# A change to a kernel

A Trainium2 kernel in raw Bass for eight cores. Each change is traced through the code before it is run; then its result is given, and at the end why.

## The inputs

From the reference program:

~~~python
kernel_name = 'mk_prb_d1_jaxref_2048_a9c745'
~~~

The reference program's inputs, by name, type and shape, before any split over the cores:

~~~text
L0_attn_x: float32 [2, 8192, 2048]
L0_attn_Wq: float32 [2048, 2048]
L0_attn_bq: float32 [2048]
L0_attn_Wk: float32 [2048, 512]
L0_attn_bk: float32 [512]
L0_attn_Wv: float32 [2048, 512]
L0_attn_bv: float32 [512]
L0_attn_Wo: float32 [2048, 2048]
L0_attn_bo: float32 [2048]
L0_ffn_wq_gate: int32 [5632, 2048]
L0_ffn_s_gate: float32 [5632]
L0_ffn_wq_up: int32 [5632, 2048]
L0_ffn_s_up: float32 [5632]
L0_ffn_wq_down: int32 [2048, 5632]
L0_ffn_s_down: float32 [2048]
~~~

## The kernel

This version passes the check below. Parts that the changes do not touch are left out, as marked.

~~~python
import contextlib
import math
import numpy as np
import concourse.bass as bass
import concourse.mybir as mybir
from concourse.bass_utils import run_bass_kernel_spmd
F32 = mybir.dt.float32
BF16 = mybir.dt.bfloat16
I32 = mybir.dt.int32
U8 = mybir.dt.uint8
AF = mybir.ActivationFunctionType
ALU = mybir.AluOpType
AX = mybir.AxisListType
T = 8192
D = 2048
OWN = 2048
NCH = 16
NHT = 44
NDT = 16
EXPS = 1.0 / math.sqrt(128.0)
# ... lines 21 to 29 stand in the diff
UBASE = [0]
for _u in range(64):
    UBASE.append(UBASE[-1] + unit_pairs(_u))
NPAIR = UBASE[64]
def pair_of(n):
    U = 0
# ... lines 36 to 38 left out
PAIRS = [pair_of(_n) for _n in range(NPAIR)]
def pair_c0(n):
    U, i = PAIRS[n]
    return 64 * max(i - 8 * (U // 16), 0)
def acc_count(n):
    U, i = PAIRS[n]
    q = U // 16
    before = UBASE[U] - max(0, U - 16)
# ... lines 47 to 49 left out
class Plan:
    def __init__(self):
        self.pe, self.act, self.dve, self.pool, self.sp = [], [], [], [], []
        self.t = 0.0
        self.bank_free = {6: None, 7: None}
        self.next_bank = 6
        self.items = []
        self.item_end = []
        self.cast_key = []
    def step(self, dur, *job):
        self.pe.append(job)
        self.t += dur
    def on(self, engine, key, *job):
# ... lines 63 to 88 stand in the diff
    p = Plan()
    used = [None] * len(ITEMS)
    def item_done(n):
        used[n] = p.t
# ... lines 93 to 112 left out
    T_end = {}
    def transposes(tau):
        for half in range(2):
# ... lines 116 to 124 stand in the diff
        ht, up = gq.pop(0)
        g_part(ht, 0, up)
# ... lines 127 to 132 left out
    for r in range(NCH):
# ... lines 134 to 142 left out
        for t4 in range(4):
# ... lines 144 to 150 left out
            for _ in range(slots[t4]):
                next_g()
        p.on(p.pool, p.t + 1.0, "vst", r)
        if 3 <= r < 15:
# ... lines 155 to 185 stand in the diff
            _, kind, x = pend.pop(0)
            b = p.next_bank
            w = p.bank_free[b]
            if kind == "L":
# ... lines 190 to 197 stand in the diff
                p.on(p.dve, p.t + 0.1, "qnev", x, b)
                if x % 4 == 3:
                    push(p.t + 1.0, "C1", x // 4)
            elif kind == "C1":
                p.step(0.2, "C1", x, b, w)
                p.bank_free[b] = ("c1", x + 1)
                p.on(p.dve, p.t + 0.1, "c1", x, b)
                push(p.t + 4.5, "C2", x)
            elif kind == "C2":
                p.step(0.1, "C2", x, b, w)
                p.bank_free[b] = ("c2", x + 1)
                p.on(p.dve, p.t + 0.1, "c2", x, b)
    def push(t, kind, x):
        pend.append((t, kind, x))
        pend.sort()
    def bg_pieces(jobs):
        for kind, q, x in jobs:
            total = {"G": 16, "U": 16, "Q": 16, "D": 44, "O": 16}[kind]
            b, w = take_bank()
            j = {"G": NHT * q + x, "U": NHT * q + x, "Q": 16 * q + x, "D": 16 * q + x,
                 "O": 16 * q + x}[kind]
            for k0 in range(0, total, 4):
                p.step(4 * MM, kind, j, b, w if k0 == 0 else None, k0, k0 + 4)
                if kind == "D" and k0 == 20:
                    item_done(ITEM_AT[("D", q, x, 0)])
                if k0 + 4 < total:
                    yield True
                    if 8 <= k0 < total - 4:
                        smalls(True)
            if kind in "GU":
                end_g(j, b, kind == "U", ITEM_AT[("G", q, x, 0)])
            elif kind == "Q":
                item_done(ITEM_AT[("Q", q, x, 0)])
                p.bank_free[b] = ("qev", j + 1)
                p.on(p.act, p.t + 0.05, "qev", j, b)
                p.on(p.dve, p.t + 1.7, "qrope", j)
                if x % 4 == 3:
                    push(p.t + 2.5, "QN", j // 4)
                if x == 15 and q < 3:
                    p.on(p.sp, p.t + 5.0, "qtab", q + 1)
            else:
                last = ITEM_AT[(kind, q, x, 1 if kind == "D" else 0)]
                item_done(last)
                m = RES_AT[(kind, q, x)]
                p.bank_free[b] = ("res", m + 1)
                p.on(p.dve, p.t + 0.1, "rev", m, b)
                p.on(p.pool, p.t + 1.0, "rst", m)
                if m + 4 < len(RES):
                    p.on(p.sp, p.t + 4.0, "res", m + 4)
            if kind == "U" and x == NHT - 1 and q < 3:
                p.on(p.sp, p.t + 0.1, "xnT", q + 1)
            yield True
        yield False
# ... lines 251 to 263 stand in the diff
        p.step(MM * (2 * 512 - 2 * c0 - (32 if i >= 8 * (U // 16) else 0)) / 512, "AV", n)
        if n % 4 == 3:
            b = n // 4
            if b + 3 < NPAIR // 4:
                p.on(p.sp, p.t + 0.2, "kv", b + 3)
        if i == unit_pairs(U) - 1:
            push(p.t + 4.0, "L", U)
# ... lines 271 to 284 stand in the diff
        att_total = sum(4 * (512 - pair_c0(n)) / 512 for n in pairs) * MM
        reserve = 24.0
        bg = bg_pieces(jobs)
# ... lines 288 to 294 stand in the diff
        b0 = bg_done
        def fill(upto):
            nonlocal more, bg_done
            while more and bg_done < upto:
# ... lines 299 to 304 stand in the diff
            p.step(dur, "S", n)
            p.on(p.act, p.t + 0.05, "exp", n)
            U, i = PAIRS[n]
# ... lines 308 to 312 left out
                p.on(p.dve, p.t + 1.5, "uend", U)
# ... lines 314 to 319 stand in the diff
        for n in range(pairs[-1] - AV_LAG + 1, pairs[-1] + 1):
            fill(bg_done + 1.0)
# ... lines 322 to 342 stand in the diff
    def dram_in(name, shape, dt=F32):
        return nc.dram_tensor(name, shape, dt, kind="ExternalInput").ap()
    x_in = dram_in("x_perm", [T, D])
# ... lines 346 to 350 left out
    wgu_in = dram_in("wgu8", [128, NHT, 4096], U8)
# ... lines 352 to 355 left out
    outT = nc.dram_tensor("outT", [D, OWN], F32, kind="ExternalOutput").ap()
# ... lines 357 to 364 stand in the diff
    def put(name, shape, dt, nbytes):
        nonlocal pos
        ap = at(name, pos, shape, dt)
        pos += (nbytes + 31) & ~31
        return ap
    xnT = put("xnT", [128, 16 * 512], BF16, 16384)
    xnT3 = xnT.rearrange("p (a c) -> p a c", a=16)
    gu_off = pos
    guT = put("guT", [128, NHT * 512], BF16, 45056)
    gu3 = guT.rearrange("p (a c) -> p a c", a=NHT)
    wbf = [put(f"wbf{i}", [128, 4096], BF16, 8192) for i in range(3)]
    kb = put("kb", [128, 512], F32, 2048)
    t1 = put("t1", [128, 512], F32, 2048)
# ... lines 378 to 382 left out
    mask_f, ident_f = cst[:, 0:128], cst[:, 128:256]
# ... lines 384 to 386 left out
    ident_bf = put("ident_bf", [128, 128], BF16, 256)
# ... lines 388 to 397 left out
    nkr = put("nkr", [128, 4], F32, 16)
# ... lines 399 to 416 stand in the diff
    own = put("own", [128, 16 * 128], BF16, 4096)
    own3 = own.rearrange("p (a c) -> p a c", a=16)
    vst = [put(f"vst{i}", [128, 2048], BF16, 4096) for i in range(2)]
    vst4 = [v.rearrange("p (g t d) -> p g t d", g=4, t=4) for v in vst]
# ... lines 421 to 432 stand in the diff
    qT = [put(f"qT{i}", [128, 512], BF16, 1024) for i in range(QR)]
    fold = put("fold", [128, 512], F32, 2048)
    qtab = put("qtab_s", [128, 1024], F32, 4096)
    feat = [put(f"feat{i}", [128, 512], BF16, 1024) for i in range(QF)]
# ... lines 437 to 439 left out
    acc3 = acc.rearrange("p (e c) -> p e c", e=2)
# ... lines 441 to 448 stand in the diff
    BK = [P[:, 512 * i: 512 * (i + 1)] for i in range(8)]
# ... lines 450 to 460 left out
        kind, q, x, half = ITEMS[n]
# ... lines 462 to 468 left out
    with contextlib.ExitStack() as stack:
        def sem(name):
            return stack.enter_context(nc.semaphore(name))
        s_cst = sem("const_ld")
        s_ini = sem("dve_init")
        s_xl = [sem(f"x_ld{i}") for i in range(4)]
# ... lines 475 to 480 left out
        s_rs = sem("rstd")
        s_nm = sem("normalized")
# ... lines 483 to 498 left out
        s_nrun = sem("k_norm_running")
# ... lines 500 to 505 stand in the diff
        s_U = sem("up_mm")
# ... lines 507 to 521 left out
        s_qr = sem("q_rope")
# ... lines 523 to 537 left out
        s_hi = sem("sum_hi")
# ... lines 539 to 546 stand in the diff
                return
            kind, count = w
            if kind == "gu":
                e.wait_ge(s_gu, count)
            elif kind == "a":
                e.wait_ge(s_a, count)
            elif kind == "qev":
                e.wait_ge(s_qsq, count)
            elif kind == "res":
# ... lines 556 to 561 stand in the diff
                e.wait_ge(s_c1, count)
            elif kind == "c2":
                e.wait_ge(s_c2, count)
        def wait_item_read(e, n):
            kind, count = item_uses(n)
            if kind == "U":
                e.wait_ge(s_U, count)
            elif kind == "Q":
                e.wait_ge(s_Q, count)
            elif kind == "O":
                e.wait_ge(s_O, count)
            elif kind == "Dh":
# ... lines 574 to 586 stand in the diff
            e.dma_start(out=cst[:], in_=cst_in[:, :]).then_inc(s_cst, 16)
            for kind, n in SP_ORDER:
                if kind == "x":
                    if n < 4:
# ... lines 591 to 600 stand in the diff
                    e.dma_start(out=wkvf[n % 4][:], in_=wkv_in[n * 128:(n + 1) * 128, :]
                                ).then_inc(s_wkl[n % 4], 16)
                elif kind == "tab":
                    if n:
                        e.wait_ge(s_krt, 4 * n)
# ... lines 606 to 619 stand in the diff
                    elif wk == "Q":
                        src, dst = wq_in[:, x], rawf[n % 3][:]
                    else:
                        src, dst = wo_in[:, x], rawf[n % 3][:]
                    e.dma_start(out=dst, in_=src).then_inc(s_wl[n % 3], 16)
# ... lines 625 to 673 left out
            for i in range(4):
                e.wait_ge(s_rst[i], 16 * (len(RES) // 4))
        def gpsimd_program(e):
# ... lines 677 to 686 stand in the diff
                                        op1=ALU.mult).then_inc(s_nw, 1)
# ... lines 688 to 697 left out
                    e.tensor_scalar(out=rstd[k][:], in0=yy[k][:], scalar1=-1.0, scalar2=None,
                                    op0=ALU.mult).then_inc(s_rs, 1)
# ... lines 700 to 709 left out
                elif kind == "own":
# ... lines 711 to 716 left out
                                  ).then_inc(s_own, 1)
# ... lines 718 to 734 stand in the diff
                    dst = z_scr if rk == "D" else outT
                    e.dma_start(out=dst[dt * 128:(dt + 1) * 128, q * 512:(q + 1) * 512],
                                in_=res[n % 4][:]).then_inc(s_rst[n % 4], 16)
            for i in range(4):
                e.wait_ge(s_rst[i], 16 * (len(RES) // 4))
        def vector_program(e):
# ... lines 741 to 743 left out
            e.tensor_scalar(out=hsg[:], in0=sgs, scalar1=0.5, scalar2=None, op0=ALU.mult)
# ... lines 745 to 766 stand in the diff
                    bn.then_inc(s_bn, 1)
                    e.wait_ge(s_bn, n + 1)
                    e.bn_aggr(out=mv[k][:], in_=st[k][:]).then_inc(s_ag, 1)
                    e.wait_ge(s_ag, n + 1)
                    e.tensor_scalar(out=hv[k][:], in0=mv[k][:, 1:2], scalar1=LN_EPS, scalar2=0.5,
                                    op0=ALU.add, op1=ALU.mult).then_inc(s_hv, 1)
# ... lines 773 to 776 left out
                    e.tensor_scalar(out=yy[k].bitcast(I32), in0=sh[k][:], scalar1=-1.0,
                                    scalar2=RSQRT_MAGIC, op0=ALU.mult,
                                    op1=ALU.add).then_inc(s_y0, 1)
# ... lines 780 to 795 left out
                elif kind == "vev":
# ... lines 797 to 800 left out
                    e.tensor_tensor(out=vst4[r % 2][:, :, t4, :],
                                    in0=BK[2 + n % 2].rearrange("p (g d) -> p g d", g=4),
                                    in1=bvb.rearrange("p (g d) -> p g d", g=4),
                                    op=ALU.add).then_inc(s_ve, 1)
                elif kind == "nev":
# ... lines 806 to 813 left out
                    if n % 4 == 3:
                        e.tensor_copy(
                            out=nkq[n // 4].rearrange("p (g r) -> p g r", g=4),
                            in_=nkr.unsqueeze(2).to_broadcast([128, 4, 4]))
# ... lines 818 to 825 stand in the diff
                                      in_=src[:, 0:1024]).then_inc(s_cA, 1)
                    else:
                        w = 2048 if wk == "G" else 1408
                        e.tensor_scalar(out=wbf[n % 3][:, 0:w], in0=src[:, 0:w],
                                        scalar1=-128.0, scalar2=None,
                                        op0=ALU.add).then_inc(s_cA, 1)
                elif kind == "a":
# ... lines 833 to 835 left out
                    e.scalar_tensor_tensor(out=aa[:], in0=tt[:], scalar=1.0, in1=BK[job[2]],
                                           op0=ALU.add, op1=ALU.mult).then_inc(s_a, 1)
                elif kind == "gu":
# ... lines 839 to 846 stand in the diff
                                           scalar=gsc[:, ht:ht + 1], in1=aa[:],
                                           op0=ALU.mult, op1=ALU.mult).then_inc(s_gu, 1)
                elif kind == "qrope":
# ... lines 850 to 852 left out
                    if n:
# ... lines 854 to 859 stand in the diff
                    e.tensor_tensor(out=t2[64:128, :], in0=kb[0:64, :],
# ... lines 861 to 868 stand in the diff
                        e.wait_ge(s_S, UBASE[n - QR + 1])
                    e.tensor_tensor(out=qT[n % QR][:], in0=t1[:], in1=t2[:],
                                    op=ALU.add).then_inc(s_qr, 1)
# ... lines 872 to 930 left out
                elif kind == "acc":
# ... lines 932 to 949 left out
                    else:
                        e.tensor_tensor(out=acc3[:, :, c0:512], in0=acc3[:, :, c0:512],
                                        in1=pb3[n % 4][:, :, c0:512],
                                        op=ALU.add).then_inc(s_acc, 1)
                elif kind == "uend":
                    e.wait_ge(s_acc, acc_count(UBASE[n + 1] - 1))
                    e.tensor_tensor(out=fold[:], in0=acc[:, 0:512], in1=acc[:, 512:1024],
                                    op=ALU.add).then_inc(s_fold, 1)
# ... lines 958 to 962 left out
                    e.tensor_tensor(out=lo[:], in0=fold[:], in1=hi[:],
# ... lines 964 to 980 stand in the diff
                    if rk == "D":
                        e.wait_ge(s_D, 16 * q + dt + 1)
                        e.scalar_tensor_tensor(out=res[n % 4][:], in0=BK[job[2]],
                                               scalar=sds[:, dt:dt + 1], in1=res[n % 4][:],
                                               op0=ALU.mult, op1=ALU.add).then_inc(s_rev, 1)
                    else:
                        e.wait_ge(s_O, 16 * q + dt + 1)
                        e.scalar_tensor_tensor(out=res[n % 4][:], in0=BK[job[2]],
                                               scalar=bos[:, dt:dt + 1], in1=res[n % 4][:],
                                               op0=ALU.add, op1=ALU.add).then_inc(s_rev, 1)
        def scalar_program(e):
            e.wait_ge(s_ini, 2)
# ... lines 993 to 1005 stand in the diff
                    if tau < 4:
                        dst = xnT3[:, 8 * half:8 * half + 8, tau * 128:(tau + 1) * 128]
                    else:
                        r, jj = (tau - 4) // 4, (tau - 4) % 4
                        dst = xc3[:, 8 * half:8 * half + 8, jj * 128:(jj + 1) * 128]
                        if r == 0:
                            e.wait_ge(s_nm, 4)
# ... lines 1013 to 1018 left out
                elif kind == "wkvc":
                    e.wait_ge(s_wkl[n % 4], 16 * (n // 4 + 1))
                    e.copy(out=wkv3[:, n, :], in_=wkvf[n % 4][:]).then_inc(s_wkc, 1)
                elif kind == "kev":
# ... lines 1023 to 1027 left out
                    e.activation(out=kb[:], in_=bank, func=AF.Identity,
                                 bias=bks[:, g:g + 1]).then_inc(s_kb, 1)
                    if r:
                        e.wait_ge(s_N, r)
                    e.activation(out=sq[g][:], in_=bank, func=AF.Square,
                                 bias=bks[:, g:g + 1]).then_inc(s_ksq, 1)
# ... lines 1034 to 1041 stand in the diff
                               in_=src[:, 1024:2048]).then_inc(s_cB, 1)
                    else:
                        a, w = (2048, 4096) if wk == "G" else (1408, 2816)
                        e.activation(out=wbf[n % 3][:, a:w], in_=src[:, a:w],
                                     func=AF.Identity, bias=n128[:]).then_inc(s_cB, 1)
                elif kind == "tanh":
                    ht = n % NHT
# ... lines 1049 to 1051 left out
                    e.activation(out=tt[:], in_=BK[job[2]], func=AF.Tanh,
                                 scale=hsg[:, ht:ht + 1]).then_inc(s_tanh, 1)
# ... lines 1054 to 1087 left out
        def tensor_program(e):
            for job in PE_ORDER:
# ... lines 1090 to 1140 left out
                elif kind in "GU":
                    q, ht = n // NHT, n % NHT
                    _, _, b, w, k0, k1 = job
                    it = ITEM_AT[("G", q, ht, 0)]
# ... lines 1145 to 1158 stand in the diff
                                       lhsT=wbf[it % 3][:, wo_ + dt * 128:wo_ + (dt + 1) * 128],
# ... lines 1160 to 1162 left out
                elif kind == "Q":
                    q, h = n // 16, n % 16
                    _, _, b, w, k0, k1 = job
# ... lines 1166 to 1173 stand in the diff
                        qmm = e.matmul(out=BK[b], lhsT=wbf[it % 3][:, dt * 128:(dt + 1) * 128],
# ... lines 1175 to 1177 left out
                elif kind == "D":
                    q, dt = n // 16, n % 16
                    _, _, b, w, k0, k1 = job
                    if k0 == 0:
                        wait_bank(e, w)
                        if dt == 0:
                            e.wait_ge(s_gu, NHT * (q + 1))
                    for ht in range(k0, k1):
# ... lines 1186 to 1193 stand in the diff
                            dmm.then_inc(s_Dh, 1)
                        elif ht == 43:
                            dmm.then_inc(s_D, 1)
                elif kind == "O":
                    q, dt = n // 16, n % 16
                    _, _, b, w, k0, k1 = job
# ... lines 1200 to 1207 stand in the diff
                        omm = e.matmul(out=BK[b], lhsT=wbf[it % 3][:, ft * 128:(ft + 1) * 128],
                                       rhs=feat[(16 * q + ft) % QF][:], start=(ft == 0),
# ... lines 1210 to 1212 left out
                elif kind == "QN":
                    _, _, b, w = job
# ... lines 1215 to 1277 left out
                elif kind == "L":
                    _, _, b, w = job
                    wait_bank(e, w)
                    e.wait_ge(s_lo, n + 1)
                    for t4 in range(4):
                        e.matmul(out=BK[b][:, t4:t4 + 1], lhsT=hi[:, t4 * 128:(t4 + 1) * 128],
                                 rhs=ones_bf[:, 0:1], start=True, stop=False)
                        lmm = e.matmul(out=BK[b][:, t4:t4 + 1],
# ... lines 1286 to 1291 stand in the diff
        blk.vector(vector_program)
# ... lines 1293 to 1314 left out
    wk = np.asarray(L0_attn_Wk, dtype=np.float32)
# ... lines 1316 to 1374 left out
~~~

## The check

Each version is built for the chip and then run in the instruction-level simulator with its race detector on. The run must end, and the outputs must be finite and agree with the reference within bounds. A version can fail by a data race, a semaphore race, a deadlock, NaN or inf, wrong values, a read of memory that it has not written, or a refusal by the build. The simulator fills memory that was never written with NaN and refuses most reads of bytes that still belong to an earlier tile. The race detector takes semaphore waits and drains, with what follows from them, as order. Queue order serves between TensorE's matmuls and transposes, except in the row-tile case below; on another engine it does not order a compute instruction's write after an earlier compute instruction's read, whatever the distance. It also counts as data races, when nothing orders them, two engines on one PSUM bank and 32-partition quadrant, reads included; two matmuls from different row tiles of one tiling mode into one bank and quadrant; and two Pool instructions in which different Q7 cores both read or both write the same 16 partitions, the cores being counted from each operand's start partition. A wait on an engine's compute instruction covers its earlier compute instructions. Most reads of SBUF or PSUM bytes last written under another tensor's name are refused, padding included.

## Change 1, to the kernel above

~~~diff
--- before.py
+++ after.py
@@ -21,9 +21,9 @@
 LN_EPS = 1e-5
 RSQRT_MAGIC = float(0x5F3759DF - 0x400000)
 NPRE = 10
-NPOST = 6
+NPOST = 16
 QR = 18
-QF = 17
+QF = 20
 MM = 0.222
 def unit_pairs(U):
     return 8 * (U // 16) + 8
@@ -63,26 +63,60 @@
         engine.append((key, len(engine), job))
     def sorted(self, engine):
         return [job for _, _, job in sorted(engine, key=lambda x: (x[0], x[1]))]
+def late_jobs():
+    gs = [(k, 0, ht) for ht in range(NHT) for k in ("G", "U")][2 * NHT - NPOST:]
+    qs = [("Q", 0, h) for h in range(16)]
+    jobs = []
+    for k in range(16):
+        jobs.append(gs[k])
+        jobs.append(qs[k])
+    return jobs
+def quarter_jobs(q):
+    jobs = []
+    gs = [(k, q, ht) for ht in range(NHT) for k in ("G", "U")]
+    if q:
+        for dt in range(NDT):
+            jobs += [("O", q - 1, dt), gs[dt]]
+        jobs += gs[NDT:]
+    qs = [("Q", q + 1, h) for h in range(16)] if q < 3 else []
+    for dt in range(NDT):
+        jobs.append(("D", q, dt))
+        if dt < 13:
+            jobs += qs[dt:dt + 1]
+        elif dt == 13:
+            jobs += qs[13:]
+    return jobs
 def weight_items():
-    items = [("G", 0, ht, 0) for ht in range(NHT)]
-    items += [("Q", 0, h, 0) for h in range(16)]
+    def items_of(jobs):
+        found = []
+        for kind, q, x in jobs:
+            if kind == "D":
+                found += [("D", q, x, 0), ("D", q, x, 1)]
+            elif kind != "U":
+                found.append((kind, q, x, 0))
+        return found
+    first = [(k, 0, ht) for ht in range(NHT) for k in ("G", "U")][:2 * NHT - NPOST]
+    items = items_of(first) + items_of(late_jobs())
     for q in range(4):
-        if q:
-            items += [("O", q - 1, dt, 0) for dt in range(NDT)]
-            items += [("G", q, ht, 0) for ht in range(NHT)]
-        for dt in range(NDT):
-            if dt == 13 and q < 3:
-                items += [("Q", q + 1, h, 0) for h in range(16)]
-            items += [("D", q, dt, half) for half in range(2)]
-    items += [("O", 3, dt, 0) for dt in range(NDT)]
-    return items
+        items += items_of(quarter_jobs(q))
+    return items + [("O", 3, dt, 0) for dt in range(NDT)]
 ITEMS = weight_items()
 ITEM_AT = {it: n for n, it in enumerate(ITEMS)}
+NEARLY = (2 * NHT - NPOST) // 2
+def plain(n):
+    kind, q, _, _ = ITEMS[n]
+    return kind in "QO" and q > 0
+def copied(n):
+    kind, q, _, _ = ITEMS[n]
+    return kind in "QO" and q == 0
+NCAST = [0]
+NCOPY = [0]
+for _n in range(len(ITEMS)):
+    NCAST.append(NCAST[-1] + (0 if plain(_n) else 1))
+    NCOPY.append(NCOPY[-1] + (1 if copied(_n) else 0))
 RES = []
 for _q in range(4):
-    if _q:
-        RES += [("O", _q - 1, _dt) for _dt in range(NDT)]
-    RES += [("D", _q, _dt) for _dt in range(NDT)]
+    RES += [job for job in quarter_jobs(_q) if job[0] in "DO"]
 RES += [("O", 3, _dt) for _dt in range(NDT)]
 RES_AT = {it: m for m, it in enumerate(RES)}
 def make_plan():
@@ -116,9 +150,8 @@
             p.step(8 * 0.06, "T", tau, half)
             p.on(p.act, p.t + 0.1, "te", 2 * tau + half)
         T_end[tau] = p.t
-    p.t = 14.0
     for tau in range(4):
-        p.t = 14.0 + 3.5 * tau
+        p.t = 17.5 + 4.2 * tau
         transposes(tau)
     gq = [(ht, up) for ht in range(NHT) for up in (0, 1)]
     def next_g():
@@ -155,31 +188,24 @@
             p.on(p.pool, p.t + 1.2, "own", r + 1)
         if r + 1 < NCH:
             p.on(p.sp, p.t - 24.0, "tab", r + 1)
-    p.on(p.sp, 10.0, "tab", 0)
+    p.on(p.sp, 41.0, "tab", 0)
     kv_end = p.t
-    while gq:
-        next_g()
     norm_key = {}
     for tau in range(68):
         norm_key[tau] = max(T_end[tau] - 6.0, T_end[tau - 2] + 0.3 if tau >= 2 else 0.0)
         if tau < 4:
             norm_key[tau] = T_end[tau] - 1.5
+    for tau in range(68):
         nk = norm_key[tau]
+        before = norm_key.get(tau - (4 if tau < 7 else 3), -20.0)
+        sk = 7.5 + 3.9 * tau if tau < 4 else max(nk - 13.0, before + 8.0)
+        p.on(p.dve, sk, "stat", tau)
+        p.on(p.pool, sk + 3.8, "newt", tau)
         p.on(p.act, nk, "norm", tau)
-        p.on(p.pool, nk - 3.0, "newt", tau)
-        p.on(p.dve, nk - 6.4, "stat", tau)
-        if tau < 4:
-            p.on(p.sp, -10.0 + 0.1 * tau, "x", tau)
-        else:
-            p.on(p.sp, norm_key[tau - 4 if tau < 6 else tau - 2] + 0.2, "x", tau)
+        p.on(p.sp, -10.0 + 0.1 * tau if tau < 4 else before + 0.2, "x", tau)
     for i in range(16):
-        p.on(p.sp, 1.0 + 0.5 * i if i < 4 else 15.0 + 1.5 * i, "wkvl", i)
-        p.on(p.act, 13.0 + 1.5 * i, "wkvc", i)
-    state = {"U": 0}
-    def small_q_norm(j4, wait_bank):
-        p.step(1.0, "QN", j4, wait_bank[0], wait_bank[1])
-        p.bank_free[wait_bank[0]] = ("qn", j4 + 1)
-        p.on(p.dve, p.t + 0.1, "qnev", j4, wait_bank[0])
+        p.on(p.sp, 13.0 + 1.8 * i, "wkvl", i)
+        p.on(p.act, 33.0 + 2.0 * i, "wkvc", i)
     pend = []
     def smalls(in_job):
         while pend and pend[0][0] <= p.t:
@@ -190,8 +216,16 @@
                 p.step(0.5, "L", x, b, w)
                 p.bank_free[b] = ("rec", x + 1)
                 p.on(p.dve, p.t + 0.1, "rec", x, b)
-                p.on(p.pool, p.t + 1.0, "rR", x)
-                p.on(p.dve, p.t + 8.0, "feat", x)
+                push(p.t + 1.6, "RT", x)
+            elif kind == "RT":
+                p.step(0.2, "RT", x, b, w)
+                p.bank_free[b] = ("rT", x + 1)
+                p.on(p.dve, p.t + 0.1, "rTe", x, b)
+                push(p.t + 0.9, "RB", x)
+            elif kind == "RB":
+                p.step(0.4, "RB", x, b, w)
+                p.bank_free[b] = ("ft", x + 1)
+                p.on(p.dve, p.t + 0.1, "feat", x, b)
             elif kind == "QN":
                 p.step(1.0, "QN", x, b, w)
                 p.bank_free[b] = ("qn", x + 1)
@@ -251,13 +285,10 @@
     for m in range(4):
         p.on(p.sp, kv_end + 8.0 + 0.1 * m, "res", m)
     p.on(p.sp, kv_end + 4.0, "qtab", 0)
-    g = bg_pieces([("Q", 0, h) for h in range(16)])
+    g = bg_pieces(late_jobs())
     while next(g):
         pass
-    p.on(p.sp, p.t + 1.0, "xnT", 1)
     AV_LAG = 2
-    done_av = {"n": 0}
-    kv_need = []
     def attention_av(n):
         U, i = PAIRS[n]
         c0 = pair_c0(n)
@@ -271,14 +302,7 @@
     for b in range(3):
         p.on(p.sp, kv_end + 6.0 + 0.1 * b, "kv", b)
     for q in range(4):
-        jobs = []
-        if q:
-            jobs += [("O", q - 1, dt) for dt in range(NDT)]
-            jobs += [(k, q, ht) for ht in range(NHT) for k in ("G", "U")]
-        for dt in range(NDT):
-            if dt == 13 and q < 3:
-                jobs += [("Q", q + 1, h) for h in range(16)]
-            jobs.append(("D", q, dt))
+        jobs = quarter_jobs(q)
         cost = {"G": 16, "U": 16, "Q": 16, "D": 44, "O": 16}
         total = sum(cost[k] for k, _, _ in jobs) * MM
         pairs = range(UBASE[16 * q], UBASE[16 * q + 16])
@@ -288,7 +312,7 @@
         more = True
         bg_done, att_done = 0.0, 0.0
         if q == 0:
-            while bg_done < 14.0 and more:
+            while (bg_done < 14.0 or pend) and more:
                 t0 = p.t
                 more = next(bg)
                 bg_done += p.t - t0
@@ -299,6 +323,14 @@
                 t0 = p.t
                 more = next(bg)
                 bg_done += p.t - t0
+        def spread_unit(U):
+            nonlocal more
+            while any(kind in ("L", "RT", "RB") and x <= U for _, kind, x in pend):
+                if more:
+                    fill(bg_done + 0.1)
+                else:
+                    p.t = max(p.t, pend[0][0])
+                    smalls(False)
         for n in pairs:
             c0 = pair_c0(n)
             dur = 2 * (512 - c0) / 512 * MM
@@ -314,6 +346,8 @@
             att_done += dur
             fill(b0 + (total - b0 - reserve) * att_done / att_total)
             if n - AV_LAG >= pairs[0]:
+                if PAIRS[n - AV_LAG][1] == 0:
+                    spread_unit(PAIRS[n - AV_LAG][0] - 2)
                 attention_av(n - AV_LAG)
             att_done += dur
             fill(b0 + (total - b0 - reserve) * att_done / att_total)
@@ -322,21 +356,28 @@
             attention_av(n)
         while more:
             more = next(bg)
-    while pend:
-        p.t = max(p.t, pend[0][0])
-        smalls(False)
+        while pend:
+            p.t = max(p.t, pend[0][0])
+            smalls(False)
     bg = bg_pieces([("O", 3, dt) for dt in range(NDT)])
     while next(bg):
         pass
+    cast = {}
     for n, it in enumerate(ITEMS):
-        key = used[n - 3] + 0.15 if n >= 3 else 4.0 + 0.1 * n
-        p.on(p.dve, key, "cA", n)
-        p.on(p.act, key, "cB", n)
+        cast[n] = max(used[n - 3] + 0.15, cast[n - 1] + 0.01) if n >= 3 else 21.5 + 2.0 * n
+        if not plain(n):
+            p.on(p.dve, cast[n], "cA", n)
+            p.on(p.act, cast[n], "cB", n)
+        if copied(n):
+            p.on(p.pool, cast[n] + 2.0, "cp", n)
         if n < 3:
             p.on(p.sp, -5.0 + 0.1 * n, "w", n)
+        elif plain(n):
+            p.on(p.sp, cast[n], "w", n)
+        elif NEARLY <= n < NEARLY + 3:
+            p.on(p.sp, max(cast[n - 3] + 2.2, T_end[67] + 1.0), "w", n)
         else:
-            prev = used[n - 6] + 0.15 if n >= 6 else 4.0 + 0.1 * (n - 3)
-            p.on(p.sp, prev + 2.2, "w", n)
+            p.on(p.sp, cast[n - 3] + 2.2, "w", n)
     return p
 def build_program():
     nc = bass.Bass("TRN2", target_bir_lowering=False)
@@ -357,8 +398,9 @@
     kt_scr = nc.dram_tensor("kt_scr", [4, 128, T], BF16, kind="Internal").ap()
     v_scr = nc.dram_tensor("v_scr", [128, 4, 64 * 128], BF16, kind="Internal").ap()
     xo_scr = nc.dram_tensor("xo_scr", [3, 128, 16, 512], BF16, kind="Internal").ap()
+    wq_scr = nc.dram_tensor("wq_scr", [128, 16, 2048], BF16, kind="Internal").ap()
+    wo_scr = nc.dram_tensor("wo_scr", [128, 16, 2048], BF16, kind="Internal").ap()
     z_scr = nc.dram_tensor("z_scr", [D, OWN], F32, kind="Internal").ap()
-    rs_scr = nc.dram_tensor("rs_scr", [2, 512], F32, kind="Internal").ap()
     def at(name, off, shape, dt):
         return nc.alloc_sbuf_tensor_at(name, shape, dt, offset=off).ap()
     pos = 16896
@@ -399,18 +441,19 @@
     nkt = put("nkt", [128, 4], F32, 16)
     cm = put("cm", [16, 2], F32, 8)
     cc = [put(f"cc{i}", [16, 1], F32, 4) for i in range(6)]
+    sel = put("sel", [8, 512], BF16, 1024)
     dg = put("dg", [16, 16], BF16, 32)
-    st = [put(f"st{i}", [128, 24], F32, 96) for i in range(2)]
-    mv = [put(f"mv{i}", [128, 2], F32, 8) for i in range(2)]
-    hv = [put(f"hv{i}", [128, 1], F32, 4) for i in range(2)]
-    sh = [put(f"sh{i}", [128, 1], I32, 4) for i in range(2)]
-    yy = [put(f"yy{i}", [128, 1], F32, 4) for i in range(2)]
-    yb = [put(f"yb{i}", [128, 1], F32, 4) for i in range(2)]
-    rstd = [put(f"rstd{i}", [128, 1], F32, 4) for i in range(2)]
-    nmr = [put(f"nmr{i}", [128, 1], F32, 4) for i in range(2)]
+    mv = [put(f"mv{i}", [128, 2], F32, 8) for i in range(3)]
+    hv = [put(f"hv{i}", [128, 1], F32, 4) for i in range(3)]
+    sh = [put(f"sh{i}", [128, 1], I32, 4) for i in range(3)]
+    yy = [put(f"yy{i}", [128, 1], F32, 4) for i in range(3)]
+    yb = [put(f"yb{i}", [128, 1], F32, 4) for i in range(3)]
+    rstd = [put(f"rstd{i}", [128, 1], F32, 4) for i in range(3)]
+    nmr = [put(f"nmr{i}", [128, 1], F32, 4) for i in range(3)]
     pos = (pos + 63) & ~63
     phase = pos
     xb = [put(f"xb{i}", [128, D], F32, 8192) for i in range(2)]
+    xb.append(at("xb2", gu_off + 36 * 1024, [128, D], F32))
     xnb = [put(f"xnb{i}", [128, D], BF16, 4096) for i in range(2)]
     raw0 = [put(f"raw0_{i}", [128, 4096], U8, 4096) for i in range(3)]
     tab = put("tab", [128, 1024], F32, 4096)
@@ -421,12 +464,17 @@
     kout = [put(f"kout{i}", [128, 512], BF16, 1024) for i in range(2)]
     wkv = put("wkv_s", [128, 16 * 1024], BF16, 32768)
     wkv3 = wkv.rearrange("p (a c) -> p a c", a=16)
+    st = [put(f"st{i}", [128, 24], F32, 96) for i in range(3)]
     xc_off = pos
     xc = put("xc", [128, 16 * 512], BF16, 16384)
     xc3 = xc.rearrange("p (a c) -> p a c", a=16)
     assert pos <= 229344, pos
-    xs = xb + [at(f"xs{i}", xc_off + 8192 * i, [128, D], F32) for i in range(2)]
-    wkvf = [at(f"wkvf{i}", gu_off + 28 * 1024 + 4096 * i, [128, 1024], F32) for i in range(4)]
+    xs = xb + [at("xs3", xc_off, [128, D], F32)]
+    wkvf = [at(f"wkvf{i}", gu_off + 20 * 1024 + 4096 * i, [128, 1024], F32) for i in range(4)]
+    def x_slot(tau):
+        return tau if tau < 4 else (tau - 4) % 3
+    def x_loads(tau):
+        return 1 if tau < 4 else (tau - 4) // 3 + 2
     pos = phase
     raw = [put(f"raw{i}", [128, 8192], U8, 8192) for i in range(3)]
     rawf = [r.bitcast(F32) for r in raw]
@@ -441,8 +489,9 @@
     kvb = [put(f"kvb{i}", [128, 2048], BF16, 4096) for i in range(3)]
     hi = put("hi", [128, 512], BF16, 1024)
     lo = put("lo", [128, 512], BF16, 1024)
-    r4 = [put(f"r4_{i}", [128, 4], F32, 16) for i in range(2)]
-    rb = [put(f"rb{i}", [128, 512], F32, 2048) for i in range(2)]
+    r4 = put("r4", [128, 4], F32, 16)
+    r8 = put("r8", [128, 8], BF16, 16)
+    rT = put("rT", [8, 128], BF16, 256)
     res = [put(f"res{i}", [128, 512], F32, 2048) for i in range(4)]
     assert pos <= 229344, pos
     P = nc.alloc_psum_tensor("P", [128, 4096], F32).ap()
@@ -500,6 +549,7 @@
         s_own = sem("own_copied")
         s_ost = sem("own_store")
         s_wl = [sem(f"w_ld{i}") for i in range(3)]
+        s_cp = [sem(f"w_copy{i}") for i in range(3)]
         s_cA = sem("w_cast_dve")
         s_cB = sem("w_cast_act")
         s_G = sem("gate_mm")
@@ -539,8 +589,12 @@
         s_lo = sem("sum_lo")
         s_L = sem("l_mm")
         s_rec = sem("l_recip")
-        s_rst4 = [sem(f"r4_store{i}") for i in range(2)]
-        s_rbl = [sem(f"rb_ld{i}") for i in range(2)]
+        s_rh = sem("l_recip_hi")
+        s_r8 = sem("l_recip_split")
+        s_RT = sem("l_recip_turn_mm")
+        s_rTe = sem("l_recip_turned")
+        s_RB = sem("l_recip_spread_mm")
+        s_rb = sem("l_recip_copied")
         s_ft = sem("feat")
         def wait_bank(e, w):
             if w is None:
@@ -556,6 +610,10 @@
                 e.wait_ge(s_rev, count)
             elif kind == "rec":
                 e.wait_ge(s_rec, count)
+            elif kind == "rT":
+                e.wait_ge(s_rTe, count)
+            elif kind == "ft":
+                e.wait_ge(s_ft, count)
             elif kind == "qn":
                 e.wait_ge(s_qn, count)
             elif kind == "c1":
@@ -574,13 +632,28 @@
                 e.wait_ge(s_Dh, count)
             else:
                 e.wait_ge(s_D, count)
+        def wait_copy(e, n):
+            e.wait_ge(s_cp[n % 3], 16 * sum(1 for m in range(n % 3, n + 1, 3) if copied(m)))
+        def wait_item_free(e, n):
+            if n >= 3:
+                wait_item_read(e, n - 3)
+                if copied(n - 3):
+                    wait_copy(e, n - 3)
+        def wait_item_there(e, n, casts):
+            if plain(n):
+                e.wait_ge(s_wl[n % 3], 16 * (n // 3 + 1))
+            else:
+                if "A" in casts:
+                    e.wait_ge(s_cA, NCAST[n + 1])
+                if "B" in casts:
+                    e.wait_ge(s_cB, NCAST[n + 1])
         NMASK = [0]
         for n in range(NPAIR):
             U, i = PAIRS[n]
             NMASK.append(NMASK[-1] + (1 if i >= 8 * (U // 16) else 0))
         def raw_view(n):
             kind = ITEMS[n][0]
-            if n < NHT:
+            if n < NEARLY:
                 return raw0[n % 3]
             return rawf[n % 3] if kind in "QO" else raw[n % 3]
         def sync_program(e):
@@ -591,10 +664,10 @@
                         e.dma_start(out=xs[n][:], in_=x_q0[n * 128:(n + 1) * 128, :]
                                     ).then_inc(s_xl[n], 16)
                     else:
-                        e.wait_ge(s_nm, n - 3 if n < 6 else n - 1)
+                        e.wait_ge(s_nm, n - 3 if n < 7 else n - 2)
                         j = n - 4
-                        e.dma_start(out=xb[n % 2][:], in_=x_in[j * 128:(j + 1) * 128, :]
-                                    ).then_inc(s_xl[n % 2], 16)
+                        e.dma_start(out=xs[x_slot(n)][:], in_=x_in[j * 128:(j + 1) * 128, :]
+                                    ).then_inc(s_xl[x_slot(n)], 16)
                 elif kind == "wkvl":
                     if n >= 4:
                         e.wait_ge(s_wkc, n - 3)
@@ -606,14 +679,20 @@
                     e.dma_start(out=tab[:], in_=ktab_in[:, n]).then_inc(s_tab, 16)
                 elif kind == "w":
                     wk, q, x, half = ITEMS[n]
+                    if plain(n):
+                        wait_item_free(e, n)
+                        wait_copy(e, ITEM_AT[(wk, 0, x, 0)])
+                        src = (wq_scr if wk == "Q" else wo_scr)[:, x]
+                        e.dma_start(out=wbf[n % 3][:, 0:2048], in_=src).then_inc(s_wl[n % 3], 16)
+                        continue
                     if n >= 3:
-                        e.wait_ge(s_cA, n - 2)
-                        e.wait_ge(s_cB, n - 2)
-                    if NHT <= n < NHT + 3:
+                        e.wait_ge(s_cA, NCAST[n - 2])
+                        e.wait_ge(s_cB, NCAST[n - 2])
+                    if NEARLY <= n < NEARLY + 3:
                         e.wait_ge(s_nm, 68)
                         e.wait_ge(s_T, 136)
                     if wk == "G":
-                        src, dst = wgu_in[:, x], (raw0 if n < NHT else raw)[n % 3][:, 0:4096]
+                        src, dst = wgu_in[:, x], (raw0 if n < NEARLY else raw)[n % 3][:, 0:4096]
                     elif wk == "D":
                         src = wd_in[:, x, half * 2816:(half + 1) * 2816]
                         dst = raw[n % 3][:, 0:2816]
@@ -677,10 +756,10 @@
             nw = 0
             for kind, n in POOL_ORDER:
                 if kind == "newt":
-                    k = n % 2
+                    k = n % 3
                     e.wait_ge(s_y0, n + 1)
-                    if n >= 2:
-                        e.wait_ge(s_nm, n - 1)
+                    if n >= 3:
+                        e.wait_ge(s_nm, n - 2)
                     for it in range(3):
                         e.tensor_scalar(out=yb[k][:], in0=yy[k][:], scalar1=yy[k][:],
                                         scalar2=hv[k][:], op0=ALU.mult,
@@ -718,17 +797,12 @@
                     e.wait_ge(s_own, n - 3)
                     e.dma_start(out=xo_scr[q - 1][:, :, j * 128:(j + 1) * 128],
                                 in_=own3[:, :, :]).then_inc(s_ost, 16)
-                elif kind == "rR":
-                    k = n % 2
-                    e.wait_ge(s_rec, n + 1)
-                    e.dma_start(out=rs_scr[k].rearrange("(t p) -> p t", p=128),
-                                in_=r4[k][:], allow_slow_non_contiguous=True
-                                ).then_inc(s_rst4[k], 16)
-                    e.wait_ge(s_rst4[k], 16 * (n // 2 + 1))
-                    if n >= 2:
-                        e.wait_ge(s_ft, n - 1)
-                    e.dma_start(out=rb[k][:], in_=rs_scr[k].partition_broadcast(128)
-                                ).then_inc(s_rbl[k], 16)
+                elif kind == "cp":
+                    wk, q, x, half = ITEMS[n]
+                    e.wait_ge(s_cA, NCAST[n + 1])
+                    e.wait_ge(s_cB, NCAST[n + 1])
+                    e.dma_start(out=(wq_scr if wk == "Q" else wo_scr)[:, x],
+                                in_=wbf[n % 3][:, 0:2048]).then_inc(s_cp[n % 3], 16)
                 elif kind == "rst":
                     rk, q, dt = RES[n]
                     e.wait_ge(s_rev, n + 1)
@@ -745,22 +819,25 @@
             e.memset(ones_bf[:], 1.0)
             e.memset(neg16[:], -1.0)
             e.memset(nkr[:], 0.0)
+            e.tensor_tensor(out=sel.rearrange("k (t m) -> k t m", t=4),
+                            in0=ident_f[0:8, 0:4].unsqueeze(2).to_broadcast([8, 4, 128]),
+                            in1=ident_f[0:8, 4:8].unsqueeze(2).to_broadcast([8, 4, 128]),
+                            op=ALU.add)
             e.memset(n128[:], -128.0).then_inc(s_ini, 1)
             e.wait_ge(s_ini, 1)
             e.tensor_tensor(out=gsc[:], in0=hsg[:], in1=sus, op=ALU.mult).then_inc(s_ini, 1)
             e.wait_ge(s_ini, 2)
-            krt = 0
+            ropes, feats = 0, 0
             cn = 0
             for job in DVE_ORDER:
                 kind, n = job[0], job[1]
                 if kind == "stat":
-                    k = n % 2
-                    src = xs[n] if n < 4 else xb[n % 2]
-                    sl = n if n < 4 else n % 2
-                    e.wait_ge(s_xl[sl], 16 if n < 4 else 16 * ((n - 4) // 2 + 2))
-                    if n >= 2:
-                        e.wait_ge(s_rs, n - 1)
-                        e.wait_ge(s_nm, n - 1)
+                    k = n % 3
+                    src = xs[x_slot(n)]
+                    e.wait_ge(s_xl[x_slot(n)], 16 * x_loads(n))
+                    if n >= 3:
+                        e.wait_ge(s_rs, n - 2)
+                        e.wait_ge(s_nm, n - 2)
                     for c in range(4):
                         bn = e.bn_stats(out=st[k][:, 6 * c:6 * c + 6],
                                         in_=src[:, 512 * c:512 * (c + 1)])
@@ -818,8 +895,7 @@
                 elif kind == "cA":
                     wk, q, x, half = ITEMS[n]
                     e.wait_ge(s_wl[n % 3], 16 * (n // 3 + 1))
-                    if n >= 3:
-                        wait_item_read(e, n - 3)
+                    wait_item_free(e, n)
                     src = raw_view(n)
                     if wk in "QO":
                         e.tensor_copy(out=wbf[n % 3][:, 0:1024],
@@ -839,8 +915,10 @@
                     q, ht = n // NHT, n % NHT
                     e.wait_ge(s_U, n + 1)
                     e.wait_ge(s_a, n + 1)
-                    if n == 28:
+                    if n == 20:
                         e.wait_ge(s_wkc, 16)
+                    if n == 36:
+                        e.wait_ge(s_nm, 68)
                     if q and ht == 0:
                         e.wait_ge(s_D, 16 * q)
                     e.scalar_tensor_tensor(out=gu3[:, ht, :], in0=BK[job[2]],
@@ -854,6 +932,9 @@
                         e.wait_ge(s_qr, n)
                     else:
                         e.wait_ge(s_kr, 64)
+                    if feats:
+                        e.wait_ge(s_ft, feats)
+                    ropes = n + 1
                     e.tensor_tensor(out=t1[:], in0=kb[:], in1=qtab[:, 0:512], op=ALU.mult)
                     e.tensor_tensor(out=t2[0:64, :], in0=kb[64:128, :],
                                     in1=qtab[64:128, 512:1024], op=ALU.mult)
@@ -861,8 +942,8 @@
                                     in1=qtab[0:64, 512:1024], op=ALU.mult).then_inc(s_qrt, 1)
                     e.wait_ge(s_qrt, n + 1)
                     if n == 0:
-                        e.wait_ge(s_cA, NHT)
-                        e.wait_ge(s_cB, NHT)
+                        e.wait_ge(s_cA, NEARLY)
+                        e.wait_ge(s_cB, NEARLY)
                         e.wait_ge(s_krt, 64)
                         e.wait_ge(s_ost, 192)
                     if n >= QR:
@@ -964,17 +1045,33 @@
                                     op=ALU.subtract).then_inc(s_lo, 1)
                 elif kind == "rec":
                     e.wait_ge(s_L, n + 1)
-                    if n >= 2:
-                        e.wait_ge(s_rst4[n % 2], 16 * (n // 2))
-                    e.reciprocal(out=r4[n % 2][:], in_=BK[job[2]][:, 0:4]).then_inc(s_rec, 1)
+                    e.reciprocal(out=r4[:], in_=BK[job[2]][:, 0:4]).then_inc(s_rec, 1)
+                    e.wait_ge(s_rec, n + 1)
+                    if n:
+                        e.wait_ge(s_RT, n)
+                    e.tensor_copy(out=r8[:, 0:4], in_=r4[:]).then_inc(s_rh, 1)
+                    e.wait_ge(s_rh, n + 1)
+                    e.tensor_tensor(out=r8[:, 4:8], in0=r4[:], in1=r8[:, 0:4],
+                                    op=ALU.subtract).then_inc(s_r8, 1)
+                elif kind == "rTe":
+                    e.wait_ge(s_RT, n + 1)
+                    if n:
+                        e.wait_ge(s_RB, n)
+                    e.tensor_copy(out=rT[:], in_=BK[job[2]][0:8, 0:128]).then_inc(s_rTe, 1)
                 elif kind == "feat":
                     U = n
-                    e.wait_ge(s_rbl[n % 2], 16 * (n // 2 + 1))
+                    e.wait_ge(s_RB, n + 1)
+                    e.wait_ge(s_qr, ropes)
+                    if n:
+                        e.wait_ge(s_ft, n)
+                    e.tensor_copy(out=t1[:], in_=BK[job[2]]).then_inc(s_rb, 1)
+                    e.wait_ge(s_rb, n + 1)
                     e.wait_ge(s_av, UBASE[U + 1])
                     if U >= QF:
                         e.wait_ge(s_O, 16 * ((U - QF) // 16 + 1))
-                    e.tensor_tensor(out=feat[U % QF][:], in0=BK[4 + U % 2], in1=rb[n % 2][:],
+                    e.tensor_tensor(out=feat[U % QF][:], in0=BK[4 + U % 2], in1=t1[:],
                                     op=ALU.mult).then_inc(s_ft, 1)
+                    feats = n + 1
                 elif kind == "rev":
                     rk, q, dt = RES[n]
                     e.wait_ge(s_rl[n % 4], 16 * (n // 4 + 1))
@@ -993,13 +1090,12 @@
             for job in ACT_ORDER:
                 kind, n = job[0], job[1]
                 if kind == "norm":
-                    k = n % 2
-                    src = xs[n] if n < 4 else xb[n % 2]
+                    k = n % 3
                     e.wait_ge(s_rs, n + 1)
                     if n >= 2:
                         e.wait_ge(s_T, 2 * (n - 1))
-                    e.activation(out=xnb[k][:], in_=src[:], func=AF.Identity, scale=rstd[k][:],
-                                 bias=nmr[k][:]).then_inc(s_nm, 1)
+                    e.activation(out=xnb[n % 2][:], in_=xs[x_slot(n)][:], func=AF.Identity,
+                                 scale=rstd[k][:], bias=nmr[k][:]).then_inc(s_nm, 1)
                 elif kind == "te":
                     tau, half = n // 2, n % 2
                     e.wait_ge(s_T, n + 1)
@@ -1034,8 +1130,7 @@
                 elif kind == "cB":
                     wk, q, x, half = ITEMS[n]
                     e.wait_ge(s_wl[n % 3], 16 * (n // 3 + 1))
-                    if n >= 3:
-                        wait_item_read(e, n - 3)
+                    wait_item_free(e, n)
                     src = raw_view(n)
                     if wk in "QO":
                         e.copy(out=wbf[n % 3][:, 1024:2048],
@@ -1145,14 +1240,14 @@
                     if k0 == 0:
                         wait_bank(e, w)
                         if kind == "G":
-                            e.wait_ge(s_cA, it + 1)
+                            wait_item_there(e, it, "A")
                             if ht == 0:
                                 if q == 0:
                                     e.wait_ge(s_te, 8)
                                 else:
                                     e.wait_ge(s_xnl, 16 * q)
                         else:
-                            e.wait_ge(s_cB, it + 1)
+                            wait_item_there(e, it, "B")
                     wo_ = 2048 if kind == "U" else 0
                     for dt in range(k0, k1):
                         gmm = e.matmul(out=BK[b],
@@ -1166,8 +1261,7 @@
                     it = ITEM_AT[("Q", q, h, 0)]
                     if k0 == 0:
                         wait_bank(e, w)
-                        e.wait_ge(s_cA, it + 1)
-                        e.wait_ge(s_cB, it + 1)
+                        wait_item_there(e, it, "AB")
                         if h == 0 and q:
                             e.wait_ge(s_xnl, 16 * q)
                     for dt in range(k0, k1):
@@ -1186,8 +1280,7 @@
                         it = ITEM_AT[("D", q, dt, ht // 22)]
                         hh = ht % 22
                         if hh == 0:
-                            e.wait_ge(s_cA, it + 1)
-                            e.wait_ge(s_cB, it + 1)
+                            wait_item_there(e, it, "AB")
                         dmm = e.matmul(out=BK[b], lhsT=wbf[it % 3][:, hh * 128:(hh + 1) * 128],
                                        rhs=gu3[:, ht, :], start=(ht == 0), stop=(ht == 43))
                         if ht == 21:
@@ -1200,8 +1293,7 @@
                     it = ITEM_AT[("O", q, dt, 0)]
                     if k0 == 0:
                         wait_bank(e, w)
-                        e.wait_ge(s_cA, it + 1)
-                        e.wait_ge(s_cB, it + 1)
+                        wait_item_there(e, it, "AB")
                         if dt == 0:
                             e.wait_ge(s_ft, 16 * (q + 1))
                     for ft in range(k0, k1):
@@ -1286,6 +1378,21 @@
                                        lhsT=lo[:, t4 * 128:(t4 + 1) * 128],
                                        rhs=ones_bf[:, 0:1], start=False, stop=True)
                     lmm.then_inc(s_L, 1)
+                elif kind == "RT":
+                    _, _, b, w = job
+                    wait_bank(e, w)
+                    e.wait_ge(s_r8, n + 1)
+                    e.matmul(out=BK[b][0:8, 0:128], lhsT=r8[:], rhs=ident_bf[:], start=True,
+                             stop=True).then_inc(s_RT, 1)
+                elif kind == "RB":
+                    _, _, b, w = job
+                    wait_bank(e, w)
+                    e.wait_ge(s_rTe, n + 1)
+                    for t4 in range(4):
+                        bmm = e.matmul(out=BK[b][:, t4 * 128:(t4 + 1) * 128],
+                                       lhsT=sel[:, t4 * 128:(t4 + 1) * 128], rhs=rT[:],
+                                       start=True, stop=True)
+                    bmm.then_inc(s_RB, 1)
         blk = stack.enter_context(nc.Block())
         blk.sync(sync_program)
         blk.gpsimd(gpsimd_program)
~~~

### Trace

1. Hunks in order.
   - Constants: NPOST 16, QF 20.
   - `late_jobs`, `quarter_jobs`, `weight_items`: new job order, plus `plain`/`copied` with `NCAST`/`NCOPY`.
   - Plan: new keys for x, stat, newt and wkv.
   - Smalls: RT and RB added, on banks 6/7.
   - `spread_unit`, and a per-quarter drain of `pend`.
   - Cast and load keys, and a `cp` job on Pool.
   - DRAM: `wq_scr` and `wo_scr` in, `rs_scr` out.
   - SBUF: `sel`, three-deep statistics, `xb2` inside `guT`, `wkvf` moved, `r4/r8/rT`.
   - Semaphores: `s_cp`, `s_rh`, `s_r8`, `s_RT`, `s_rTe`, `s_RB`, `s_rb`.
   - Load and cast waits rewritten through `NCAST`.
   - DVE/ACT: stat, norm, rec, rTe and feat. PE: `wait_item_there`, RT, RB.

2. x slots. `x_slot` gives tau 0..3 → 0..3, 4→0, 5→1, 6→2, 7→0. Load 6 waits `s_nm` 3 (norm 2 done, slot 2); load 7 waits `s_nm` 5 (norm 4 done, slot 0). `x_loads(4)`=2, `x_loads(7)`=3, and slot 3 loads once. The statistics are three deep, and stat n waits `s_rs` n-2 and `s_nm` n-2, which is tau n-3. These counts agree.

3. Overlays in `guT`. `wkvf` covers 20..36 KiB, which is ht 20..35; `xb2` covers 36..44 KiB, ht 36..43, ending exactly at 45056 bytes. The `gu` job waits `s_wkc` 16 at n == 20 and `s_nm` 68 at n == 36. Before those stores every reader of the old bytes is done. `xs3` shares `xc`, and `te` for r == 0 waits `s_nm` 4. The SBUF totals cannot be formed, because several `put` lines are left out.

4. Reciprocal spread. Is `sel` right? Its entry is ident[k,t] + ident[k,t+4], so rows t and t+4 are ones. `r8` holds the high part in columns 0..3 and the remainder in 4..7. RT turns [128,8] into 8 x 128, `rT` copies those values, and RB with K=8, M=128 sums high and low into every partition. Operands are bf16 in SBUF and the outputs stay inside one bank. `r8` is rewritten after `s_RT` n; `rT` after `s_RB` n. `r4` is rewritten after `s_L`, whose matmul follows the previous RT on PE in the planned order. The Trainium skill states that matmuls start and complete in program order, and that RT waited on `s_r8`.

5. `t1` is now shared by qrope and feat. feat waits `s_qr` `ropes` and then `s_ft` n; qrope waits `s_ft` `feats`. Both cover the last reader. Could AV of unit U block before RB of U-2 has been issued? `spread_unit(PAIRS[n - AV_LAG][0] - 2)` issues it first, and the quarter drain precedes O's `s_ft` 16(q+1).

6. feat ring of 20. U=20 waits `s_O` 16. Unit 20 ends 5/16 into quarter 1, about 174 us of background, while 16 O and 16 G/U jobs take about 114 us. U=36 waits 32, U=52 waits 48, with similar slack. No cycle appears here.

7. Scratch copies. `cp` n waits both casts; `wait_item_free` on the next use of the slot waits `wait_copy(n-3)`. A plain load waits the copy of its quarter-0 counterpart. For `s_cp[n%3]`, an earlier copy n-3 is awaited by cast n, so copies on one semaphore do not overlap.

8. Weight load semaphores. Every load, plain or cast, does `.then_inc(s_wl[n % 3], 16)`, and its consumer waits `16 * (n // 3 + 1)`. Is load n-3 always complete before load n is issued? There are four cases.
   - Cast after cast: `e.wait_ge(s_cA, NCAST[n - 2])` includes cast n-3, which waited for its load. Covered.
   - Plain after plain: `wait_item_free(e, n)` waits for PE to have read item n-3. Covered.
   - Plain after cast: the same wait covers it.
   - Cast after plain: `NCAST[n-2]` counts no cast for n-3, since `plain(n-3)` adds 0. The raw buffer is still safe, but nothing in this wait names load n-3.

9. Does the fourth case occur? In quarter 0, for dt up to 12, the items run D h0, D h1, Q, with period 3, so Q follows Q and D follows D. At dt == 13 `jobs += qs[13:]` yields D13h0=c, D13h1=c+1, Q13=c+2, Q14=c+3, Q15=c+4, D14h0=c+5. Item c+5 has n-3 = c+2, which is Q(1,13), plain. So it occurs.

10. Order on SP there. Q13's load has key `cast[c+2]`, and D14h0's load has `cast[n - 3] + 2.2`, which is `cast[c+2]` + 2.2. Q14's plain load is keyed after used[D13h0], about 5.3 us after Q12 ended, so it lies later and its waits do not stand between. D14h0 waits `s_cA` and `s_cB` at NCAST[c+3], whose last cast is c+1, D13h1. That cast needed load c+1 and the reading of c-2, neither of which says that Q13's load landed. Any kv or res load in between waits on AV or result progress, which does not involve Q13's weights (Q13 comes later on PE).

11. Consequence. Two DMAs on `s_wl[(c+2)%3]` can be in flight at once. PE waits for Q13 with `s_wl[n % 3]` at 16*((c+2)//3+1). The Trainium skill says that DMA increments arrive one per engine, that in-flight DMAs sharing a semaphore can fill each other's count, and that two DMAs are not ordered by sharing a queue. Early increments of D14h0 can therefore meet Q13's wait. The planned gap of 2.2 us is only a sort key, not a wait.

12. The same recurs. In quarter 1 the sequence O,G,O repeats for 24 items, and then G8 at offset 24 follows O14 at offset 21 in the same slot; G8's `NCAST[n-2]` ends at G6's cast. Dt 13 of later quarters repeats step 10.

13. Weighing. Data values would usually be right, since Q13's load normally lands first. The missing order holds on every schedule, so a race detector is expected to report a wait that different increments can meet, at the first such pair in quarter 0. No earlier fault was found in the printed lines. The forecast is a semaphore race on `s_wl`.

Verdict before the run: it fails with a semaphore race (chance of passing: 13 in 100).

### Result

The version failed with a semaphore race.

~~~text
SemaphoreRace: PE (I-34704) waits for semaphore $140 w_ld2 >= 544, which can be met by SP (I-854) (incremented it to 544) and also by SP (I-863) (incremented it to 560): on hardware the wait may pass after either.
~~~

## Trying a fix

Steps 8 to 11 found this: PE's wait for Q13, item 101, is w_ld2 >= 544, and item 104, D14h0, makes 560 because NCAST[102] names no load of 101. SP must await load n - 3 before a cast item's load; one line there covers step 12 too.

~~~diff
--- before.py
+++ after.py
@@ -689,4 +689,6 @@
                         e.wait_ge(s_cA, NCAST[n - 2])
                         e.wait_ge(s_cB, NCAST[n - 2])
+                        if plain(n - 3):
+                            e.wait_ge(s_wl[n % 3], 16 * (n // 3))
                     if NEARLY <= n < NEARLY + 3:
                         e.wait_ge(s_nm, 68)
~~~

The count 16 * (n // 3) is exactly loads n % 3 through n - 3, so item 104 waits for 544 before it can add 560, and its increment follows those PE counts. The awaited load is earlier in SP order and needs nothing behind it, so no cycle arises. No buffer or semaphore is added. The risk is a fault in quarters 1 to 3 that this stop hid, such as the planned order around O and feat. Chance of passing: 76 in 100.

The patched version passed the check.

The run confirms that the printed race is gone and that no second fault in quarters 1 to 3 stood behind it in the simulator; the patched version was not run on a chip. The wait cures the fault: where item n - 3 is plain, the load of a cast item n is issued only after load n - 3 has landed. It gives up the overlap of those two loads and holds SP's later loads meanwhile. It also covers items 105 and 106.

## Why change 1 failed

The rule comes from the message: a wait that two different increments can meet is a semaphore race. An increment that the wait did not count is safe once it is ordered after the wait, or after the counted ones. In the earlier kernel `e.wait_ge(s_cA, n - 2)` included the cast of item n-3, which had waited for that load.

A run on the chip could go wrong. The Trainium skill's DMA page says per-engine increments of two DMAs in flight can fill each other's count.

The trace in hindsight. The trace's forecast was right. Steps 8 to 11 decided it: c is 99.

Step 12 is false in "In quarter 1": the O items there are ("O", 0, dt), which are `copied`, not `plain`, so `NCAST[n-2]` does count O14's cast. The O14-to-G8 case arises first in quarter 2, with O(1,14). Its "Dt 13 of later quarters" holds for quarters 1 and 2, since quarter 3 has no Q jobs. The patched version orders all of these by its test `plain(n - 3)`.

Step 3 left the SBUF total open because of left-out lines; the build and the passing run settle it. The pass also supports steps 4 to 7 in the simulator. Step 4's last sentence misattributes one point: that RT waits on `s_r8` is in the code, `e.wait_ge(s_r8, n + 1)`, not in the skill; its argument stands.

To carry over. When some loads of a ring skip the cast stage but keep the shared DMA semaphore, check at every switch from skipped to cast items that the next load on that semaphore still waits for something proving the previous load landed.
